# A change to a kernel

A Trainium2 kernel in raw Bass. Each change is traced through the code before it is run; then its result is given, and at the end why.

## The inputs

From the reference program:

~~~python
kernel_name = 'mk_metaformer_d1_conv_nchw1024_r2_1088f7'
~~~

The reference program's inputs, by name, type and shape:

~~~text
x: float32 [4, 512, 24, 24]
L0_conv_global_token: float32 [1, 1, 128]
L0_conv_in_proj_w: float32 [512, 128]
L0_conv_conv_w: float32 [256, 4]
L0_conv_conv_b: float32 [256]
L0_conv_x_proj_w: float32 [40, 256]
L0_conv_dt_proj_w: float32 [256, 8]
L0_conv_dt_proj_b: float32 [256]
L0_conv_A_log: float32 [256, 16]
L0_conv_D: float32 [256]
L0_conv_out_proj_w: float32 [128, 256]
L0_ffn_gate_w: float32 [8, 512]
L0_ffn_w1: float32 [8, 512, 1024]
L0_ffn_w2: float32 [8, 1024, 512]
L0_ffn_w3: float32 [8, 512, 1024]
L0_ffn_sw1: float32 [1, 512, 1024]
L0_ffn_sw2: float32 [1, 1024, 512]
L0_ffn_sw3: float32 [1, 512, 1024]
~~~

## The kernel

This version passes the check below. Parts that the changes do not touch are left out, as marked.

~~~python
import concourse.bass as bass
from concourse import mybir
from contextlib import ExitStack
def kernel_body(nc, x, token, in_w, conv_w, conv_b, xp_w, dtp_w, dtp_b,
                                     A_log, D_skip, out_w, gate_w, w1, w2, w3, sw1, sw2, sw3, out):
    fp32, bf16, i32 = mybir.dt.float32, mybir.dt.bfloat16, mybir.dt.int32
    ALU, ACT, AX = mybir.AluOpType, mybir.ActivationFunctionType, mybir.AxisListType
    ds = bass.ds
    P = 128
    B, C, H, W = x.shape
    R = 2
    RR = R * R
    PIX = H * W
    HALF = in_w.shape[0] // 2 // P
    NS = A_log.shape[1]
    RANK = dtp_w.shape[1]
    TAPS = conv_w.shape[1]
    HIST = TAPS - 1
    JC = 6
    HC = H // JC
    CP = HC * W
    T = CP * RR
    NCH = B * JC
    BC = 2 * NS
    E = gate_w.shape[0]
    I = w1.shape[2]
    IK = I // P
    TOK = B * PIX
    SHT = TOK // P
    RTT = (2 * TOK + E * (P - 1)) // P
    NT = SHT + RTT
    SETW = 3 * I * RR
    SCAN0 = 2 * I * RR
    EPS_C, EPS_T = 1e-6, 1e-5
    RING = 4
    RK = 3 * BC
    SETUP = 7
    TOKEN_DONE = SETUP + 19
    R_CHOSEN = 33
    xrows = nc.dram_tensor("xrows", (NT * P, C), fp32, kind="Internal").ap()
    yrows = nc.dram_tensor("yrows", (NT * P, C), fp32, kind="Internal").ap()
    ctx = ExitStack()
    with ctx:
        def sb(name, shape, dt=fp32):
            return ctx.enter_context(nc.sbuf_tensor(name, shape, dt))
        def sem(name):
            return ctx.enter_context(nc.semaphore(name))
        X = sb("X", [P, B * RR, PIX])
        WALL = sb("WALL", [P, 2 * SETW])
# ... lines 50 to 60 left out
        at = [0]
        def part(n):
            v = WALL[:, SCAN0 + at[0]:SCAN0 + at[0] + n]
            at[0] += n
            assert SCAN0 + at[0] <= 2 * SETW
            return v
        def halves():
            return part(HALF * T).rearrange("p (h t) -> p h t", h=HALF)
        dA = [halves() for _ in range(RING)]
        dBu = [halves() for _ in range(3)]
        hs = [halves() for _ in range(RING)]
        hC = [halves() for _ in range(RING)]
        Cs = [part(T) for _ in range(RING)]
        yd = halves()
        cen, sq, cen2, sq2 = (part(T).rearrange("p (r q) -> p r q", r=RR) for _ in range(4))
        u2 = sb("u2", [P, 2, HALF * T])
        u = [u2[:, k, :].rearrange("p (h t) -> p h t", h=HALF) for k in range(2)]
        z = [sb(f"z{k}", [P, HALF, T]) for k in range(2)]
        dt = [sb(f"dt{k}", [P, HALF, T]) for k in range(2)]
        dtu = [sb(f"dtu{k}", [P, HALF, T]) for k in range(2)]
        seq = [sb(f"seq{k}", [P, HIST + T]) for k in range(2)]
        S = [sb(f"S{k}", [3 * BC, T], bf16) for k in range(2)]
        Rm = sb("Rm", [2 * BC, T])
        dtr = sb("dtr", [RANK, T])
        absx = sb("absx", [P, HALF, T])
        relx = sb("relx", [P, HALF, T])
        expx = sb("expx", [P, HALF, T])
        lnx = sb("lnx", [P, HALF, T])
        onex = sb("onex", [P, HALF, T])
        st = sb("st", [P, 4, CP])
        st2 = sb("st2", [P, 4, CP])
        rows = [sb(f"rows{k}", [CP, C]) for k in range(2)]
        carry = sb("carry", [P, NS, HALF])
        h0 = sb("h0", [P, NS, HALF])
        tokh = sb("tokh", [P, HIST])
        sel = sb("sel", [3 * BC, BC, P], bf16)
        Wu = sb("Wu", [P, HALF, TAPS, P])
        Wz = sb("Wz", [P, HALF, P])
        Wx = sb("Wx", [P, HALF, RK + RANK])
        Wd = sb("Wd", [RANK, HALF, P])
        Wo = sb("Wo", [P, HALF, P])
        cb = sb("cb", [P, HALF])
# ... lines 103 to 105 left out
        def raw(t, lo, n, parts=P):
            return t.rearrange("p h t -> p (h t)")[0:parts, lo:lo + n]
# ... lines 108 to 112 left out
        ow_raw = raw(dBu[1], 16, 256)
        gw_raw = raw(dBu[2], 0, 512, E)
        al_raw = raw(hs[0], 0, HALF * NS).rearrange("p (h k) -> p h k", h=HALF)
        zrow = sb("zrow", [P, P])
        bank = [ctx.enter_context(nc.psum_tensor(f"bank{k}", [P, 512], fp32)) for k in range(8)]
        Yb = [bank[0], bank[1]]
        Bb = [bank[2], bank[3]]
        Cb = bank[4]
        M0, M2, M1 = bank[5], bank[6], bank[7]
        s_in = sem("inputs_loaded")
        s_const = sem("constants_made")
        s_setup = sem("setup_step")
        s_passed = sem("pool_passed_its_waits")
        s_zero = sem("zero_rows_written")
        s_x0, s_x = sem("x_of_image_0_loaded"), sem("x_loaded")
        s_w = sem("expert_weights_loaded")
        f_mean, f_cen, f_sq, f_var, f_ln, f_rsq = (sem("f_" + n) for n in
                                                   "mean centred squared var ln rsqrt".split())
        f_st = sem("f_stat_step")
        f_seq = sem("f_seq_written")
# ... lines 133 to 138 left out
        f_rank = sem("f_rank_copied")
        f_abs = sem("f_abs_relu")
        f_exp = sem("f_exp")
        f_ln1 = sem("f_ln1p")
        f_nd = sem("f_rounding_of_1p")
        f_dt1 = sem("f_dt_small")
        f_dt, f_dtu = sem("f_dt"), sem("f_dtu")
        m_B, m_C = sem("m_B_in_psum"), sem("m_C_in_psum")
        m_dA, m_Cs = sem("m_dA"), sem("m_C_copied")
        m_dBu, m_h = sem("m_dBu"), sem("m_h_scanned")
        m_hC, m_carry = sem("m_hC"), sem("m_carry")
        m_y = sem("m_y_added")
        b_yd, b_ydz, b_ops, b_x = (sem("b_" + n) for n in "y_read gated out_in_psum residual".split())
        b_mean, b_cen, b_sq, b_var, b_ln, b_rsq = (sem("b_" + n) for n in
                                                   "mean centred squared var ln rsqrt".split())
        b_st = sem("b_stat_step")
        b_xn = sem("b_normalised")
        b_tr, b_rows, b_lps, b_log = (sem("b_" + n) for n in
                                      "transposed rows_copied logits_in_psum logits".split())
        b_out = [sem("b_rows_stored0"), sem("b_rows_stored1")]
# ... lines 159 to 178 left out
        def flat(t):
            return t[:, :, :].rearrange("p h t -> p (h t)")
# ... lines 181 to 200 left out
        NLOAD = [0]
        NCONST = 9
        def weights_of(q, ws):
            a, b3, b2 = (sw1[0], sw3[0], sw2[0]) if q == 0 else (w1[q - 1], w3[q - 1], w2[q - 1])
            return ((ws[:, 0:4096].rearrange("p (r i) -> p r i", r=RR), a.rearrange("(c r) i -> c r i", r=RR)),
                    (ws[:, 4096:8192].rearrange("p (r i) -> p r i", r=RR), b3.rearrange("(c r) i -> c r i", r=RR)),
                    (ws[:, 8192:12288].rearrange("p (k n) -> p k n", k=IK), b2.rearrange("(k p) n -> p k n", p=P)))
        def peeled(eng, stop, body):
            body(0)
            with eng.Fori(1, stop) as i:
                body(i)
        def started(i):
            return not (isinstance(i, int) and i == 0)
        block = ctx.enter_context(nc.Block())
        def xchunk(b, j):
            return X[:, ds(b * RR, RR), j * CP:(j + 1) * CP] if not isinstance(b, int) else \
                X[:, b * RR:(b + 1) * RR, j * CP:(j + 1) * CP]
        def batches(eng, body):
            body(0, True, False)
            with eng.Fori(1, B - 1) as b:
                body(b, False, False)
            body(B - 1, False, True)
        @block.sync
        def _(sp):
# ... lines 225 to 241 left out
            def load_x(b, done):
                sp.dma_start(X[:, b * RR:(b + 1) * RR, :].rearrange("p r q -> p (r q)"),
                             x[b].rearrange("(c r) h w -> c (r h w)", r=RR)).then_inc(done, 16)
# ... lines 245 to 248 left out
            for b in range(1, B):
                load_x(b, s_x)
            sp.wait_ge(s_const, NCONST)
            with sp.Fori(SHT, NT) as t:
                sp.dma_start(xrows[ds(t * P, P), :].rearrange("p (r c) -> p r c", r=RR),
                             zrow[:, :].unsqueeze(1).to_broadcast([P, RR, P])).then_inc(s_zero, 16)
            def batch(b, first, last):
                for j in range(JC):
                    g = b * JC + j
                    if first and j == 0:
                        continue
                    sp.wait_ge(b_rows, g)
                    sp.dma_start(xrows[ds((g - 1) * CP, CP), :], rows[(j + 1) % 2][:, :])\
                      .then_inc(b_out[(j + 1) % 2], 16)
            batches(sp, batch)
            sp.wait_ge(b_rows, NCH)
            sp.dma_start(xrows[(NCH - 1) * CP:NCH * CP, :], rows[1][:, :]).then_inc(b_out[1], 16)
            sp.wait_ge(b_out[0], 16 * (NCH // 2))
            sp.wait_ge(b_out[1], 16 * (NCH // 2))
            sp.wait_ge(b_yd, NCH)
            def load_tile(t, k):
                sp.dma_start(xin[k], xrows[ds(t * P, P), :]).then_inc(t_x[k], 16)
            def store_tile(t, k):
                sp.wait_ge(t_y, t + 1)
                sp.dma_start(yrows[ds(t * P, P), :], yout[k]).then_inc(t_out[k], 16)
            def two_tiles(t2):
                for k in range(2):
                    sp.wait_ge(t_xps, 2 * t2 + k + 1)
                    load_tile(2 * t2 + k + 2, k)
                    store_tile(2 * t2 + k, k)
# ... lines 279 to 293 left out
            def load_shared(b):
                for j in range(JC):
                    g = b * JC + j
                    k = j % 2
                    if started(b) or j > 1:
                        sp.wait_ge(c_s, g if j == 0 else g - 1)
                    sp.dma_start(ysh[k], yrows[ds(g * CP, CP), :]).then_inc(c_sh[k], 16)
                sp.wait_ge(c_x, (b + 1) * JC)
                sp.dma_start(out[ds(b, 1), :, :, :].rearrange("a (c r) h w -> c (a r h w)", r=RR),
                             X[:, ds(b * RR, RR), :].rearrange("p r q -> p (r q)")).then_inc(c_out, 16)
            peeled(sp, B, load_shared)
            sp.wait_ge(c_out, 16 * B)
        @block.gpsimd
        def _(pool):
            pool.memset(ident[:, :], 0.0).then_inc(s_const, 1)
            pool.memset(meanw[:, :], 1.0 / C).then_inc(s_const, 1)
            pool.memset(sel[:, :, :], 0.0).then_inc(s_const, 1)
            pool.memset(tri[:, :], 1.0)
            pool.memset(one96[:, :], 1.0)
# ... lines 313 to 316 left out
            pool.affine_select(out=ident[:, :], in_=ident[:, :], compare_op=ALU.not_equal, fill=1.0,
                               base=0, pattern=[[-1, P]], channel_multiplier=1).then_inc(s_const, 1)
            pool.affine_select(out=tri[:, :], in_=tri[:, :], compare_op=ALU.is_gt, fill=0.0,
                               base=0, pattern=[[1, CP]], channel_multiplier=-1)
            pool.affine_select(out=low[:, :, :], in_=low[:, :, :], compare_op=ALU.is_gt, fill=0.0,
                               base=0, pattern=[[1, E], [-1, E]], channel_multiplier=0)
            pool.iota(tileno[:, :], pattern=[[1, RTT]], base=0, channel_multiplier=0)
            for q in range(3):
                if q:
                    pool.wait_ge(s_const, 5 + q)
                pool.affine_select(out=sel[:, :, :], in_=sel[:, :, :], compare_op=ALU.not_equal, fill=1.0,
                                   base=-BC * q, pattern=[[-1, BC], [0, P]], channel_multiplier=1)\
                    .then_inc(s_const, 1)
            pool.memset(carry[:, :, :], 0.0).then_inc(s_const, 1)
            def on_a_count():
                pool.sem_inc(s_passed, 1)
            def softplus_tail(n, g, k):
                if n == 12:
                    pool.wait_ge(f_ln1, g + 1)
                    pool.wait_ge(f_nd, g + 1)
                    if not (isinstance(g, int) and g < 2):
                        pool.wait_ge(m_dA, NS * (g - 1))
                        pool.wait_ge(m_dBu, NS * (g - 1))
                    pool.tensor_tensor(dt[k][:, :, :], lnx[:, :, :], onex[:, :, :], ALU.subtract).then_inc(f_dt1, 1)
                if n == 13:
# ... lines 342 to 347 left out
            def history(g, k, start):
                if not (isinstance(g, int) and g < 2):
                    pool.wait_ge(f_zps, 2 * (g - 1))
                if start:
                    on_a_count()
                    pool.tensor_copy(seq[k][:, 0:HIST], tokh[:, :]).then_inc(f_hist, 1)
                else:
                    pool.wait_ge(f_seq, g)
                    on_a_count()
                    pool.tensor_copy(seq[k][:, 0:HIST], seq[1 - k][:, T:T + HIST]).then_inc(f_hist, 1)
# ... lines 358 to 364 left out
            def batch(b, first, last):
                for j in range(JC):
                    g, k = b * JC + j, j % 2
                    front = not (last and j == JC - 1)
                    front1 = not (last and j >= JC - 2)
                    front0 = not (last and j >= JC - 3)
                    for n in range(NS):
                        i = NS * g + n
                        m = n % RING
                        if front1 and n == 9:
                            history(g + 2, k, j == JC - 2)
                        pool.wait_ge(m_h, i + 1)
                        pool.wait_ge(m_Cs, i + 1)
                        if not (first and j == 0 and n < RING):
                            pool.wait_ge(m_y, i - RING + 1)
                        pool.tensor_tensor(hC[m], hs[m], Cs[m].unsqueeze(1).to_broadcast([P, HALF, T]),
                                           ALU.mult).then_inc(m_hC, 1)
                        pool.tensor_copy(carry[:, n, :], hs[m][:, :, T - 1]).then_inc(m_carry, 1)
                        if front:
                            softplus_tail(n, g + 1, 1 - k)
            batches(pool, batch)
            pool.wait_ge(b_x, NCH)
# ... lines 387 to 392 left out
            def load_rows(g, k):
                pool.dma_start(rows[k][:, :], xrows[ds(g * CP, CP), :]).then_inc(r_ld[k], 16)
            pool.wait_ge(b_out[0], 16 * (NCH // 2))
            pool.wait_ge(b_out[1], 16 * (NCH // 2))
            load_rows(0, 0)
            load_rows(1, 1)
# ... lines 399 to 403 left out
            def scatter(g2):
                for k in range(2):
# ... lines 406 to 414 left out
                    for s in range(2):
                        pool.indirect_dma_start(
                            out=xrows, out_offset=bass.IndirectOffsetOnAxis(ap=ixc[:, s, k:k + 1], axis=0),
                            in_=rows[k][:, :], in_offset=None).then_inc(r_sc[k], 16)
            peeled(pool, NCH // 2, scatter)
            for q in range(2, E + 1):
# ... lines 421 to 433 left out
            def gather(g2):
                for k in range(2):
# ... lines 436 to 443 left out
                    for s, dst in enumerate((y0, y1)):
                        pool.indirect_dma_start(
                            out=dst[k], out_offset=None, in_=yrows,
                            in_offset=bass.IndirectOffsetOnAxis(ap=ixc[:, s, k:k + 1], axis=0)).then_inc(c_g[k], 16)
            peeled(pool, NCH // 2, gather)
        @block.scalar
        def _(sc):
# ... lines 451 to 453 left out
            def silu_u(g, k):
                for e, h in enumerate((1, 0)):
                    sc.wait_ge(f_ups, 2 * g + e + 1)
                    if e == 0 and not (isinstance(g, int) and g < 2):
                        sc.wait_ge(b_yd, g - 1)
                        sc.wait_ge(f_dtu, g - 1)
                    nsc.activation(u[k][:, h, :], (M0, M2)[h][:, 0:T], ACT.Silu, bias=cb[:, h:h + 1])\
                       .then_inc(f_u, 1)
            def silu_z(g, k):
                sc.wait_ge(f_zc, 2 * g + 2)
                nsc.activation(z[k][:, :, :], z[k][:, :, :], ACT.Silu).then_inc(f_z, 1)
            def bc_hi(g, k):
                sc.wait_ge(f_bcps, g + 1)
                if not (isinstance(g, int) and g < 2):
                    sc.wait_ge(m_B, NS * (g - 1))
                    sc.wait_ge(m_C, NS * (g - 1))
                nsc.activation(S[k][:, :], M0[0:3 * BC, 0:T], ACT.Copy).then_inc(f_hi, 1)
                if not (isinstance(g, int) and g < 1):
                    sc.wait_ge(f_dtps, 2 * g)
                nsc.activation(dtr[:, :], M0[RK:RK + RANK, 0:T], ACT.Copy).then_inc(f_rank, 1)
            def bc_mid(g, k):
                sc.wait_ge(f_res, g + 1)
                nsc.activation(S[k][0:2 * BC, :], Rm[:, :], ACT.Copy).then_inc(f_mid, 1)
            def abs_relu(g):
                if not (isinstance(g, int) and g < 1):
                    sc.wait_ge(f_nd, g)
                    sc.wait_ge(f_dt, g)
                for h in range(HALF):
                    sc.wait_ge(f_dtps, 2 * g + h + 1)
                    nsc.activation(absx[:, h, :], (M0, M2)[h][:, 0:T], ACT.Abs, bias=db[:, h:h + 1])
                    nsc.activation(relx[:, h, :], (M0, M2)[h][:, 0:T], ACT.Relu, bias=db[:, h:h + 1])\
                       .then_inc(f_abs, 1)
            def exps(g):
                sc.wait_ge(f_abs, 2 * g + 2)
                nsc.activation(expx[:, :, :], absx[:, :, :], ACT.Exp, scale=-1.0).then_inc(f_exp, 1)
                sc.wait_ge(f_exp, g + 1)
                nsc.activation(onex[:, :, :], expx[:, :, :], ACT.Identity, bias=1.0)
            def ln_of_one_plus(g):
                sc.wait_ge(f_exp, g + 1)
                nsc.activation(lnx[:, :, :], expx[:, :, :], ACT.Ln, bias=1.0).then_inc(f_ln1, 1)
            def square(g, cen_done, sq_done, src, dst, var_done):
                sc.wait_ge(cen_done, g + 1)
                if not (isinstance(g, int) and g < 1):
                    sc.wait_ge(var_done, g)
                nsc.activation(dst, src, ACT.Square).then_inc(sq_done, 1)
            def rsqrt_ln(g, stat, st_sem, ln_sem):
                sc.wait_ge(st_sem, 5 * g + 1)
                nsc.activation(stat[:, 1, :], stat[:, 0, :], ACT.Ln).then_inc(ln_sem, 1)
            def rsqrt_exp(g, stat, ln_sem, rsq_sem):
                sc.wait_ge(ln_sem, g + 1)
                nsc.activation(stat[:, 2, :], stat[:, 1, :], ACT.Exp, scale=-0.5).then_inc(rsq_sem, 1)
            def rows_copy(g, k):
                sc.wait_ge(b_tr, g + 1)
                if not (isinstance(g, int) and g < 2):
                    sc.wait_ge(b_out[k], ((g - k) // 2) * 16 if isinstance(g, int) else (g - k) * 8)
                nsc.activation(rows[k][:, :], M1[0:CP, :], ACT.Copy).then_inc(b_rows, 1)
            def logits(g):
                sc.wait_ge(b_lps, g + 1)
                dst = Lg[:, g, :] if isinstance(g, int) else Lg[:, ds(g, 1), :].rearrange("p a e -> p (a e)")
                nsc.activation(dst, M1[0:CP, 0:E], ACT.Copy).then_inc(b_log, 1)
            sc.wait_ge(s_setup, SETUP + 1)
            for h in range(HALF):
# ... lines 516 to 518 left out
            nsc.activation(S[1][:, 0:1], M0[0:3 * BC, 4:5], ACT.Copy)
            nsc.activation(dtr[:, 0:1], M0[RK:RK + RANK, 4:5], ACT.Copy).then_inc(s_setup, 1)
            sc.wait_ge(s_setup, SETUP + 6)
            nsc.activation(S[1][0:2 * BC, 0:1], Rm[:, 0:1], ACT.Copy).then_inc(s_setup, 1)
            sc.wait_ge(s_setup, SETUP + 9)
            for h in range(HALF):
# ... lines 525 to 544 left out
            def back_piece(n, g, k):
                if n == 9:
                    square(g, b_cen, b_sq, cen2, sq2, b_var)
                if n == 14:
                    rsqrt_ln(g, st2, b_st, b_ln)
                    rsqrt_exp(g, st2, b_ln, b_rsq)
            def late_piece(n, g, k):
                if n == 2:
                    rows_copy(g, k)
                if n == 4:
                    logits(g)
            def batch(b, first, last):
                for j in range(JC):
                    g, k = b * JC + j, j % 2
                    front = not (last and j == JC - 1)
                    front1 = not (last and j >= JC - 2)
                    front0 = not (last and j >= JC - 3)
                    for n in range(NS):
                        i = NS * g + n
                        m = n % RING
                        if n == 0:
                            sc.wait_ge(f_dt, g + 1)
                        if not (first and j == 0 and n < RING):
                            sc.wait_ge(m_h, i - RING + 1)
                        for h in range(HALF):
                            a = nsc.activation(dA[m][:, h, :], dt[k][:, h, :], ACT.Exp, scale=An[:, h, n:n + 1])
                        a.then_inc(m_dA, 1)
                        sc.wait_ge(m_C, i + 1)
                        if not (first and j == 0 and n < RING):
                            sc.wait_ge(m_hC, i - RING + 1)
                        nsc.activation(Cs[m], Cb[:, 0:T], ACT.Copy).then_inc(m_Cs, 1)
                        if not (first and j < 2):
                            late_piece(n, g - 2, k)
                        if n == 5:
                            if front:
                                silu_u(g + 1, 1 - k)
                            silu_z(g, k)
                        if front:
                            if n == 7:
                                bc_hi(g + 1, 1 - k)
                            if n == 9:
                                bc_mid(g + 1, 1 - k)
                            if n == 10:
                                abs_relu(g + 1)
                        if front0 and n == 15:
                            square(g + 3, f_cen, f_sq, cen, sq, f_var)
                        if n == 11:
                            if front:
                                exps(g + 1)
                                ln_of_one_plus(g + 1)
                            if front1:
                                rsqrt_ln(g + 2, st, f_st, f_ln)
                                rsqrt_exp(g + 2, st, f_ln, f_rsq)
                        if not (first and j == 0):
                            back_piece(n, g - 1, 1 - k)
# ... lines 600 to 608 left out
            def xT_copy(t, k):
                sc.wait_ge(t_xps, t + 1)
                nsc.activation(xT[k].rearrange("p r t -> p (r t)"), bank[4][:, :], ACT.Copy).then_inc(t_xT, 1)
            def silu(t, q):
                sc.wait_ge(t_h, 2 * t + q + 1)
                if not (isinstance(t, int) and t == 0):
                    sc.wait_ge(t_act, 2 * t + q - 1)
                nsc.activation(sil[q], bank[q][:, :], ACT.Silu).then_inc(t_silu, 1)
            def y_copy(t, k):
                sc.wait_ge(t_yps, t + 1)
                if not (isinstance(t, int) and t < 2):
                    sc.wait_ge(t_out[k], (t - k) * 8)
                nsc.activation(yout[k], bank[7][:, :], ACT.Copy).then_inc(t_y, 1)
            def tile(t, k, behind, ahead):
                silu(t, 0)
                silu(t, 1)
                if behind:
                    y_copy(t - 1, 1 - k)
                if ahead:
                    xT_copy(t + 1, 1 - k)
# ... lines 629 to 640 left out
        def _(v):
# ... lines 642 to 657 left out
            v.wait_ge(s_setup, SETUP + 5)
            nv.tensor_tensor(Rm[:, 0:1], M0[0:2 * BC, 4:5], S[1][0:2 * BC, 0:1], ALU.subtract).then_inc(s_setup, 1)
            v.wait_ge(s_setup, SETUP + 7)
            nv.tensor_tensor(S[1][0:BC, 0:1], Rm[0:BC, 0:1], S[1][0:BC, 0:1], ALU.subtract).then_inc(s_setup, 1)
            v.wait_ge(s_setup, SETUP + 13)
            nv.scalar_tensor_tensor(out=onex[:, :, 0], in0=onex[:, :, 0], scalar=-1.0, in1=expx[:, :, 0],
# ... lines 664 to 674 left out
            def newton(g, stat, rsq_sem, st_sem, used):
                v.wait_ge(rsq_sem, g + 1)
                if not (isinstance(g, int) and g < 1):
                    v.wait_ge(used, g)
                nv.tensor_tensor(stat[:, 3, :], stat[:, 2, :], stat[:, 2, :], ALU.mult).then_inc(st_sem, 1)
                v.wait_ge(st_sem, 5 * g + 2)
                nv.tensor_tensor(stat[:, 3, :], stat[:, 3, :], stat[:, 0, :], ALU.mult).then_inc(st_sem, 1)
                v.wait_ge(st_sem, 5 * g + 3)
                nv.tensor_scalar(stat[:, 3, :], stat[:, 3, :], -0.5, 1.5, ALU.mult, ALU.add).then_inc(st_sem, 1)
                v.wait_ge(st_sem, 5 * g + 4)
                nv.tensor_tensor(stat[:, 3, :], stat[:, 3, :], stat[:, 2, :], ALU.mult).then_inc(st_sem, 1)
                v.wait_ge(st_sem, 5 * g + 5)
            def centre(g, b, j, mean_sem, done, dst, ps):
                v.wait_ge(mean_sem, g + 1)
                nv.tensor_tensor(dst, xchunk(b, j), ps[:, 0:CP].unsqueeze(1).to_broadcast([P, RR, CP]),
                                 ALU.subtract).then_inc(done, 1)
            def front0_piece(n, g, b, j):
                if n == 13:
                    if not (isinstance(g, int) and g < 1):
                        v.wait_ge(f_seq, g)
                    centre(g, b, j, f_mean, f_cen, cen, M0)
            def front1_piece(n, g, k):
                if n == 2:
                    v.wait_ge(f_var, g + 1)
                    if not (isinstance(g, int) and g < 1):
                        v.wait_ge(f_st, 5 * g)
                    nv.tensor_scalar(st[:, 0, :], M0[:, P:P + CP], EPS_C, None, ALU.add).then_inc(f_st, 1)
                if n == 12:
                    newton(g, st, f_rsq, f_st, f_seq)
# ... lines 704 to 712 left out
            def front2_piece(n, g, k):
                if n in (7, 9):
                    h = (n - 7) // 2
                    v.wait_ge(f_zps, 2 * g + h + 1)
                    if h == 0 and not (isinstance(g, int) and g < 2):
                        v.wait_ge(b_ydz, g - 1)
                    nv.tensor_copy(z[k][:, h, :], M2[:, 0:T]).then_inc(f_zc, 1)
                if n == 7:
                    v.wait_ge(f_hi, g + 1)
                    if not (isinstance(g, int) and g < 1):
                        v.wait_ge(f_mid, g)
                        v.wait_ge(f_lo, g)
                    nv.tensor_tensor(Rm[:, :], M0[0:2 * BC, 0:T], S[k][0:2 * BC, :], ALU.subtract).then_inc(f_res, 1)
                if n == 9:
                    v.wait_ge(f_mid, g + 1)
                    nv.tensor_tensor(S[k][0:BC, :], Rm[0:BC, :], S[k][0:BC, :], ALU.subtract).then_inc(f_lo, 1)
                if n == 12:
                    v.wait_ge(f_ln1, g + 1)
# ... lines 731 to 776 left out
            def batch(b, first, last):
                for j in range(JC):
                    g, k = b * JC + j, j % 2
                    front = not (last and j == JC - 1)
                    front1 = not (last and j >= JC - 2)
                    front0 = not (last and j >= JC - 3)
                    def times_B(n):
                        i = NS * g + n
                        v.wait_ge(m_B, i + 1)
                        if n == 0:
                            v.wait_ge(f_dtu, g + 1)
                        if not (first and j == 0 and n < 3):
                            v.wait_ge(m_h, i - 2)
                        nv.tensor_tensor(dBu[(NS * j + n) % 3], dtu[k][:, :, :],
                                         Bb[n % 2][:, 0:T].unsqueeze(1).to_broadcast([P, HALF, T]),
                                         ALU.mult).then_inc(m_dBu, 1)
                    times_B(0)
                    for n in range(NS):
                        i = NS * g + n
                        m = n % RING
                        if n < NS - 1:
                            times_B(n + 1)
                        v.wait_ge(m_dBu, i + 1)
                        v.wait_ge(m_dA, i + 1)
                        if not (first and j == 0 and n < RING):
                            v.wait_ge(m_hC, i - RING + 1)
                            v.wait_ge(m_carry, i - RING + 1)
                        for h in range(HALF):
                            init = (h0 if j == 0 else carry)[:, n, h:h + 1]
                            last_scan = nv.tensor_tensor_scan(hs[m][:, h, :], dA[m][:, h, :], dBu[(NS * j + n) % 3][:, h, :],
                                                              init, ALU.mult, ALU.add)
                        last_scan.then_inc(m_h, 1)
                        if not (first and j == 0):
                            back_piece(n, g - 1, b if j else b - 1, (j - 1) % JC, 1 - k)
                        if front:
                            front2_piece(n, g + 1, 1 - k)
                        if front1:
                            front1_piece(n, g + 2, k)
                        if front0:
                            front0_piece(n, g + 3, b if j < JC - 3 else b + 1, (j + 3) % JC)
# ... lines 817 to 820 left out
            def link(ins):
                step[0] += 1
                ins.then_inc(r_ch, 1)
                v.wait_ge(r_ch, step[0])
# ... lines 825 to 829 left out
            def g3(t):
                return t.rearrange(ge, e=E)
            def wide(t):
                return t.unsqueeze(2).to_broadcast([CP, NCH, E])
# ... lines 834 to 836 left out
            def softmax_and_greater():
                link(nv.reduce_max(mx, Lv, AX.X))
                link(nv.tensor_tensor(g3(q0), Lv, wide(mx), ALU.subtract))
                v.wait_ge(r_exp, 1)
                link(nv.reduce_sum(mx, g3(q1), AX.X))
                link(nv.reciprocal(mx, mx))
                link(nv.tensor_tensor(g3(q1), g3(q1), wide(mx), ALU.mult))
                for e in range(E):
                    s_e = g3(q1)[:, :, e:e + 1].to_broadcast([CP, NCH, E])
                    link(nv.tensor_tensor(c4[:, :, e, :], g3(q1), s_e, ALU.is_gt))
                link(nv.reduce_sum(g3(q2), c4, AX.X))
            def choose():
                for e in range(E):
                    s_e = g3(q1)[:, :, e:e + 1].to_broadcast([CP, NCH, E])
                    link(nv.tensor_tensor(c4[:, :, e, :], g3(q1), s_e, ALU.is_equal))
                    link(nv.tensor_tensor(c4[:, :, e, :], c4[:, :, e, :],
                                          low[:, e, :].unsqueeze(1).to_broadcast([CP, NCH, E]), ALU.mult))
                link(nv.reduce_sum(g3(q3), c4, AX.X))
                link(nv.tensor_tensor(q2, q2, q3, ALU.add))
                link(nv.tensor_scalar(q3, q2, 1.0, None, ALU.is_le))
            def weights_of_the_two():
                for s in range(2):
                    link(nv.tensor_scalar(q4, q2, float(s), None, ALU.is_equal))
                    link(nv.tensor_tensor(q4, q4, q1, ALU.mult))
                    link(nv.reduce_sum(wgt[:, s, :], g3(q4), AX.X))
                link(nv.tensor_tensor(mx, wgt[:, 0, :], wgt[:, 1, :], ALU.add))
                link(nv.tensor_scalar(mx, mx, 1e-20, None, ALU.add))
                link(nv.reciprocal(mx, mx))
                for s in range(2):
                    link(nv.tensor_tensor(wgt[:, s, :], wgt[:, s, :], mx, ALU.mult))
            def take_counts():
                v.wait_ge(r_ps, 1)
                link(nv.tensor_copy(q3, M0[0:CP, 0:NCH * E]))
                nv.tensor_copy(q0.rearrange(eg, e=E), M2[0:CP, 0:NCH * E].rearrange("p (g e) -> p e g", e=E))\
                  .then_inc(r_cp, 1)
                v.wait_ge(r_cp, 1)
# ... lines 873 to 908 left out
            def gate(t, q):
                v.wait_ge(t_silu, 2 * t + q + 1)
                if not (isinstance(t, int) and t == 0):
                    v.wait_ge(t_aps, 2 * t + q - 1)
                nv.tensor_tensor(act[q], sil[q], bank[2 + q][:, :], ALU.mult).then_inc(t_act, 1)
            def actT_copy(t, q):
                v.wait_ge(t_aps, 2 * t + q + 1)
                if not (isinstance(t, int) and t == 0):
                    v.wait_ge(t_yps, t)
                nv.tensor_copy(actT[q].rearrange("p k t -> p (k t)"), bank[5 + q][:, :]).then_inc(t_aT, 1)
            def tile(t, between=None):
                gate(t, 0)
                gate(t, 1)
                if between:
                    between()
                actT_copy(t, 0)
                actT_copy(t, 1)
# ... lines 926 to 936 left out
            def add_sum(b, j):
                g, k = b * JC + j, j % 2
                v.wait_ge(c_ps, g + 1)
                xv = xchunk(b, j)
                nv.tensor_tensor(xv, xv, bank[k][:, 0:T].rearrange("p (r q) -> p r q", r=RR),
                                 ALU.add).then_inc(c_x, 1)
# ... lines 943 to 962 left out
        def _(pe):
# ... lines 964 to 995 left out
            def front0_piece(n, g, b, j):
                if n == 12:
                    if isinstance(g, int) and g == 1:
                        pe.wait_ge(f_st, 1)
                    elif started(g):
                        pe.wait_ge(f_abs, 2 * (g - 1))
                    for r in range(RR):
                        last = mm(M0[:, 0:CP], meanw[:, :], xchunk(b, j)[:, r, :], start=(r == 0), stop=(r == RR - 1))
                    last.then_inc(f_mean, 1)
            def front1_piece(n, g):
                if n == 1:
                    pe.wait_ge(f_sq, g + 1)
                    for r in range(RR):
                        last = mm(M0[:, P:P + CP], meanw[:, :], sq[:, r, :], start=(r == 0), stop=(r == RR - 1))
                    last.then_inc(f_var, 1)
            def z_product(g, k, h):
                mm(M2[:, 0:T], Wz[:, h, :], seq[k][:, HIST:HIST + T], start=True, stop=True).then_inc(f_zps, 1)
            def front2_piece(n, g, k):
                if n in (0, 1, 3, 4):
# ... lines 1015 to 1033 left out
                    z_product(g, k, 0)
                if n == 8:
                    pe.wait_ge(f_zc, 2 * g + 1)
                    z_product(g, k, 1)
                if n == 9:
                    pe.wait_ge(f_rank, g + 1)
                    pe.wait_ge(f_res, g + 1)
                    pe.wait_ge(f_zc, 2 * g + 2)
                    for h in range(HALF):
                        mm((M0, M2)[h][:, 0:T], Wd[:, h, :], dtr[:, :], start=True, stop=True).then_inc(f_dtps, 1)
            def back_piece(n, g, b, j):
                if n == 6:
                    pe.wait_ge(b_ydz, g + 1)
# ... lines 1047 to 1061 left out
            def late_piece(n, g):
                if n == 1:
                    pe.wait_ge(b_xn, g + 1)
                    for r in range(RR):
                        last = te.transpose(M1[0:CP, r * P:(r + 1) * P], cen2[:, r, :], ident[:, :])
                    last.then_inc(b_tr, 1)
                if n == 3:
                    pe.wait_ge(b_rows, g + 1)
                    for r in range(RR):
                        last = mm(M1[0:CP, 0:E], cen2[:, r, :], gT[:, r, :], start=(r == 0), stop=(r == RR - 1))
                    last.then_inc(b_lps, 1)
# ... lines 1073 to 1078 left out
                    front1_piece(n, g)
            for n in range(NS):
                front2_piece(n, 0, 0)
            for n in range(NS):
                front0_piece(n, 2, 0, 2)
            pe.wait_ge(s_x, 16 * (B - 1))
            def spread(g, k, n, begun=True):
                i = NS * g + n
                if n == 0:
                    pe.wait_ge(f_lo, g + 1)
                if begun:
                    pe.wait_ge(m_dBu, i - 1)
                mm(Bb[n % 2][:, 0:T], sel[:, n, :], S[k][:, :], start=True, stop=True).then_inc(m_B, 1)
                if begun or n:
                    pe.wait_ge(m_Cs, i)
                mm(Cb[:, 0:T], sel[:, NS + n, :], S[k][:, :], start=True, stop=True).then_inc(m_C, 1)
            def add_y(g, n, begun=True):
                pe.wait_ge(m_hC, NS * g + n + 1)
                if n == 0 and begun:
                    pe.wait_ge(b_yd, g)
                for h in range(HALF):
                    last = mm(Yb[h][:, 0:T], ident[:, :], hC[n % RING][:, h, :], start=(n == 0), stop=(n == NS - 1))
                last.then_inc(m_y, 1)
            spread(0, 0, 0, False)
            spread(0, 0, 1, False)
            def batch(b, first, last):
                for j in range(JC):
                    g, k = b * JC + j, j % 2
                    front = not (last and j == JC - 1)
                    front1 = not (last and j >= JC - 2)
                    front0 = not (last and j >= JC - 3)
                    for n in range(NS):
                        if n < NS - 2:
                            spread(g, k, n + 2)
                        elif front:
                            spread(g + 1, 1 - k, n + 2 - NS)
                        if n < 3:
                            if not (first and j == 0):
                                add_y(g - 1, NS - 3 + n)
                        elif n > 3:
                            if n == 4:
                                add_y(g, 0, not (first and j == 0))
                            add_y(g, n - 3)
                        if not (first and j < 2):
                            late_piece(n, g - 2)
                        if front:
                            front2_piece(n, g + 1, 1 - k)
                        if not (first and j == 0):
                            back_piece(n, g - 1, b if j else b - 1, (j - 1) % JC)
                        if front1:
                            front1_piece(n, g + 2)
                        if front0:
                            front0_piece(n, g + 3, b if j < JC - 3 else b + 1, (j + 3) % JC)
# ... lines 1132 to 1140 left out
            def counts():
                pe.wait_ge(r_ch, R_CHOSEN)
                mm(M0[0:CP, 0:NCH * E], tri[:, :], rt[3], start=True, stop=True)
                mm(M2[0:CP, 0:NCH * E], one96[:, :], rt[3], start=True, stop=True).then_inc(r_ps, 1)
            def x_transpose(t, k):
                pe.wait_ge(t_x[k], (t - k) * 8 + 16)
                if not (isinstance(t, int) and t == 0):
                    pe.wait_ge(t_xT, t)
                for r in range(RR):
                    last = te.transpose(bank[4][:, r * P:(r + 1) * P], xin[k][:, r * P:(r + 1) * P], ident[:, :])
                last.then_inc(t_xps, 1)
            def set_of(t, routed):
                return pe.value_load(toff[0:1, ds(t, 1)], min_val=0, max_val=SETW) if routed else 0
            def up(t, k, routed):
                if routed:
                    loaded = pe.value_load(twait[0:1, ds(t, 1)], min_val=48, max_val=48 * (E + 1))
                off = set_of(t, routed)
                pe.wait_ge(s_w, loaded if routed else 48)
# ... lines 1159 to 1168 left out
            def down(t, routed):
                off = set_of(t, routed)
                for q in range(2):
                    pe.wait_ge(t_aT, 2 * t + q + 1)
                if not (isinstance(t, int) and t == 0):
                    pe.wait_ge(t_y, t)
                for c in range(IK):
                    last = mm(bank[7][:, :], actT[c // 4][:, c % 4, :],
                              WALL[:, ds(off + (2 * RR * I + c * C), C)],
                              start=(c == 0), stop=(c == IK - 1))
                last.then_inc(t_yps, 1)
            def act_transpose(t):
                for q in range(2):
                    pe.wait_ge(t_act, 2 * t + q + 1)
                    if not (isinstance(t, int) and t == 0):
                        pe.wait_ge(t_aT, 2 * t + q - 1)
                    for c in range(4):
                        last = te.transpose(bank[5 + q][:, c * P:(c + 1) * P], act[q][:, c * P:(c + 1) * P],
                                            ident[:, :])
                    last.then_inc(t_aps, 1)
            def tile(t, k, routed, behind=True, ahead=True, after_routed=None, with_counts=False):
                up(t, k, routed)
                if ahead:
                    x_transpose(t + 1, 1 - k)
                if behind:
                    down(t - 1, routed if after_routed is None else after_routed)
                if with_counts:
                    pe.wait_ge(t_aT, 2 * t)
                    counts()
                    pe.wait_ge(r_cp, 1)
                act_transpose(t)
# ... lines 1200 to 1215 left out
            def transpose_sums(b):
                for j in range(JC):
                    g, k = b * JC + j, j % 2
                    pe.wait_ge(c_s, g + 1)
                    if started(b) or j > 1:
                        pe.wait_ge(c_x, g if j == 0 else g - 1)
                    for r in range(RR):
                        last = te.transpose(bank[k][:, r * CP:(r + 1) * CP], ysum[k][:, r::RR], ident[0:CP, 0:CP])
                    last.then_inc(c_ps, 1)
            peeled(pe, B, transpose_sums)
_INS = ['x', 'L0_conv_global_token', 'L0_conv_in_proj_w', 'L0_conv_conv_w', 'L0_conv_conv_b', 'L0_conv_x_proj_w',
        'L0_conv_dt_proj_w', 'L0_conv_dt_proj_b', 'L0_conv_A_log', 'L0_conv_D', 'L0_conv_out_proj_w',
        'L0_ffn_gate_w', 'L0_ffn_w1', 'L0_ffn_w2', 'L0_ffn_w3', 'L0_ffn_sw1', 'L0_ffn_sw2', 'L0_ffn_sw3']
def kernel(**inputs):
# ... lines 1230 to 1235 left out
    for name in _INS:
        a = _np.ascontiguousarray(inputs[name])
        arrays[f"in_{name}_dram"] = a
        args.append(nc.dram_tensor(f"in_{name}_dram", a.shape, _mybir.dt.from_np(a.dtype), kind="ExternalInput").ap())
    shape = inputs['x'].shape
    args.append(nc.dram_tensor("out_0_dram", shape, _mybir.dt.float32, kind="ExternalOutput").ap())
# ... lines 1242 to 1245 left out
~~~

## The check

Each version is built for the chip and then run in the instruction-level simulator with its race detector on. The run must end, and the outputs must be finite and agree with the reference within bounds. A version can fail by a data race, a semaphore race, a deadlock, NaN or inf, wrong values, a read of memory that it has not written, or a refusal by the build. The simulator fills memory that was never written with NaN and refuses most reads of bytes that still belong to an earlier tile. The race detector takes semaphore waits and drains, with what follows from them, as order. Queue order serves between TensorE's matmuls and transposes, except in the row-tile case below; on another engine it does not order a compute instruction's write after an earlier compute instruction's read, whatever the distance. It also counts as data races, when nothing orders them, two engines on one PSUM bank and 32-partition quadrant, reads included; two matmuls from different row tiles of one tiling mode into one bank and quadrant; and two Pool instructions in which different Q7 cores both read or both write the same 16 partitions, the cores being counted from each operand's start partition. A wait on an engine's compute instruction covers its earlier compute instructions. Most reads of SBUF or PSUM bytes last written under another tensor's name are refused, padding included.

## Change 1, to the kernel above

~~~diff
--- before.py
+++ after.py
@@ -33,11 +33,13 @@
     SCAN0 = 2 * I * RR
     EPS_C, EPS_T = 1e-6, 1e-5
     RING = 4
+    CG = 2
     RK = 3 * BC
     SETUP = 7
     TOKEN_DONE = SETUP + 19
     R_CHOSEN = 33
     xrows = nc.dram_tensor("xrows", (NT * P, C), fp32, kind="Internal").ap()
+    crows = nc.dram_tensor("crows", (2, NS, T), fp32, kind="Internal").ap()
     yrows = nc.dram_tensor("yrows", (NT * P, C), fp32, kind="Internal").ap()
     ctx = ExitStack()
     with ctx:
@@ -70,7 +72,7 @@
         dBu = [halves() for _ in range(3)]
         hs = [halves() for _ in range(RING)]
         hC = [halves() for _ in range(RING)]
-        Cs = [part(T) for _ in range(RING)]
+        Cs = [part(CG * T).rearrange("p (c t) -> p c t", c=CG) for _ in range(3)]
         yd = halves()
         cen, sq, cen2, sq2 = (part(T).rearrange("p (r q) -> p r q", r=RR) for _ in range(4))
         u2 = sb("u2", [P, 2, HALF * T])
@@ -81,6 +83,7 @@
         seq = [sb(f"seq{k}", [P, HIST + T]) for k in range(2)]
         S = [sb(f"S{k}", [3 * BC, T], bf16) for k in range(2)]
         Rm = sb("Rm", [2 * BC, T])
+        bcrow = sb("bcrow", [BC, T])
         dtr = sb("dtr", [RANK, T])
         absx = sb("absx", [P, HALF, T])
         relx = sb("relx", [P, HALF, T])
@@ -93,7 +96,7 @@
         carry = sb("carry", [P, NS, HALF])
         h0 = sb("h0", [P, NS, HALF])
         tokh = sb("tokh", [P, HIST])
-        sel = sb("sel", [3 * BC, BC, P], bf16)
+        sel = sb("sel", [3 * BC, NS, P], bf16)
         Wu = sb("Wu", [P, HALF, TAPS, P])
         Wz = sb("Wz", [P, HALF, P])
         Wx = sb("Wx", [P, HALF, RK + RANK])
@@ -116,13 +119,13 @@
         zrow = sb("zrow", [P, P])
         bank = [ctx.enter_context(nc.psum_tensor(f"bank{k}", [P, 512], fp32)) for k in range(8)]
         Yb = [bank[0], bank[1]]
-        Bb = [bank[2], bank[3]]
-        Cb = bank[4]
+        Bb = [bank[2], bank[3], bank[4]]
         M0, M2, M1 = bank[5], bank[6], bank[7]
         s_in = sem("inputs_loaded")
         s_const = sem("constants_made")
         s_setup = sem("setup_step")
         s_passed = sem("pool_passed_its_waits")
+        s_sp_passed = sem("sp_passed_its_wait")
         s_zero = sem("zero_rows_written")
         s_x0, s_x = sem("x_of_image_0_loaded"), sem("x_loaded")
         s_w = sem("expert_weights_loaded")
@@ -143,8 +146,10 @@
         f_nd = sem("f_rounding_of_1p")
         f_dt1 = sem("f_dt_small")
         f_dt, f_dtu = sem("f_dt"), sem("f_dtu")
-        m_B, m_C = sem("m_B_in_psum"), sem("m_C_in_psum")
-        m_dA, m_Cs = sem("m_dA"), sem("m_C_copied")
+        m_B = sem("m_B_in_psum")
+        m_dA = sem("m_dA")
+        m_C = [sem("m_C_loaded" + str(r)) for r in range(3)]
+        f_cr, f_cst = sem("f_c_rows_copied"), sem("f_c_rows_stored")
         m_dBu, m_h = sem("m_dBu"), sem("m_h_scanned")
         m_hC, m_carry = sem("m_hC"), sem("m_carry")
         m_y = sem("m_y_added")
@@ -252,17 +257,33 @@
             with sp.Fori(SHT, NT) as t:
                 sp.dma_start(xrows[ds(t * P, P), :].rearrange("p (r c) -> p r c", r=RR),
                              zrow[:, :].unsqueeze(1).to_broadcast([P, RR, P])).then_inc(s_zero, 16)
+            def store_c(g, k):
+                sp.wait_ge(f_cr, g + 1)
+                sp.dma_start(crows[k], bcrow[NS:BC, :]).then_inc(f_cst, 16)
+            def store_rows(g, k):
+                sp.wait_ge(b_rows, g + 1)
+                sp.dma_start(xrows[ds(g * CP, CP), :], rows[k][:, :]).then_inc(b_out[k], 16)
+            store_c(0, 0)
             def batch(b, first, last):
                 for j in range(JC):
-                    g = b * JC + j
-                    if first and j == 0:
-                        continue
-                    sp.wait_ge(b_rows, g)
-                    sp.dma_start(xrows[ds((g - 1) * CP, CP), :], rows[(j + 1) % 2][:, :])\
-                      .then_inc(b_out[(j + 1) % 2], 16)
+                    g, k = b * JC + j, j % 2
+                    for q in range(NS // CG):
+                        G = j * (NS // CG) + q
+                        if q == 0:
+                            sp.wait_ge(f_cst, 16 * (g + 1))
+                            sp.sem_inc(s_sp_passed, 1)
+                        if not (first and G < 3):
+                            sp.wait_ge(m_hC, NS * g + CG * (q - 2))
+                        sp.dma_start(Cs[G % 3][:, :, :].rearrange("p c t -> p (c t)"),
+                                     crows[k, q * CG:(q + 1) * CG, :].rearrange("c t -> (c t)").unsqueeze(0)
+                                     .to_broadcast([P, CG * T])).then_inc(m_C[G % 3], 16)
+                        if q == 4 and not (first and j < 2):
+                            store_rows(g - 2, k)
+                        if q == NS // CG - 2 and not (last and j == JC - 1):
+                            store_c(g + 1, 1 - k)
             batches(sp, batch)
-            sp.wait_ge(b_rows, NCH)
-            sp.dma_start(xrows[(NCH - 1) * CP:NCH * CP, :], rows[1][:, :]).then_inc(b_out[1], 16)
+            store_rows(NCH - 2, 0)
+            store_rows(NCH - 1, 1)
             sp.wait_ge(b_out[0], 16 * (NCH // 2))
             sp.wait_ge(b_out[1], 16 * (NCH // 2))
             sp.wait_ge(b_yd, NCH)
@@ -325,7 +346,7 @@
                 if q:
                     pool.wait_ge(s_const, 5 + q)
                 pool.affine_select(out=sel[:, :, :], in_=sel[:, :, :], compare_op=ALU.not_equal, fill=1.0,
-                                   base=-BC * q, pattern=[[-1, BC], [0, P]], channel_multiplier=1)\
+                                   base=-BC * q, pattern=[[-1, NS], [0, P]], channel_multiplier=1)\
                     .then_inc(s_const, 1)
             pool.memset(carry[:, :, :], 0.0).then_inc(s_const, 1)
             def on_a_count():
@@ -374,10 +395,12 @@
                         if front1 and n == 9:
                             history(g + 2, k, j == JC - 2)
                         pool.wait_ge(m_h, i + 1)
-                        pool.wait_ge(m_Cs, i + 1)
+                        G = (NS * j + n) // CG
+                        if n % CG == 0:
+                            pool.wait_ge(m_C[G % 3], 16 * (b * (NS * JC // CG // 3) + G // 3 + 1))
                         if not (first and j == 0 and n < RING):
                             pool.wait_ge(m_y, i - RING + 1)
-                        pool.tensor_tensor(hC[m], hs[m], Cs[m].unsqueeze(1).to_broadcast([P, HALF, T]),
+                        pool.tensor_tensor(hC[m], hs[m], Cs[G % 3][:, n % CG, :].unsqueeze(1).to_broadcast([P, HALF, T]),
                                            ALU.mult).then_inc(m_hC, 1)
                         pool.tensor_copy(carry[:, n, :], hs[m][:, :, T - 1]).then_inc(m_carry, 1)
                         if front:
@@ -466,8 +489,10 @@
                 sc.wait_ge(f_bcps, g + 1)
                 if not (isinstance(g, int) and g < 2):
                     sc.wait_ge(m_B, NS * (g - 1))
-                    sc.wait_ge(m_C, NS * (g - 1))
                 nsc.activation(S[k][:, :], M0[0:3 * BC, 0:T], ACT.Copy).then_inc(f_hi, 1)
+                if not (isinstance(g, int) and g < 1):
+                    sc.wait_ge(f_cst, 16 * g)
+                nsc.activation(bcrow[:, :], M0[0:BC, 0:T], ACT.Copy).then_inc(f_cr, 1)
                 if not (isinstance(g, int) and g < 1):
                     sc.wait_ge(f_dtps, 2 * g)
                 nsc.activation(dtr[:, :], M0[RK:RK + RANK, 0:T], ACT.Copy).then_inc(f_rank, 1)
@@ -569,10 +594,6 @@
                         for h in range(HALF):
                             a = nsc.activation(dA[m][:, h, :], dt[k][:, h, :], ACT.Exp, scale=An[:, h, n:n + 1])
                         a.then_inc(m_dA, 1)
-                        sc.wait_ge(m_C, i + 1)
-                        if not (first and j == 0 and n < RING):
-                            sc.wait_ge(m_hC, i - RING + 1)
-                        nsc.activation(Cs[m], Cb[:, 0:T], ACT.Copy).then_inc(m_Cs, 1)
                         if not (first and j < 2):
                             late_piece(n, g - 2, k)
                         if n == 5:
@@ -788,7 +809,7 @@
                         if not (first and j == 0 and n < 3):
                             v.wait_ge(m_h, i - 2)
                         nv.tensor_tensor(dBu[(NS * j + n) % 3], dtu[k][:, :, :],
-                                         Bb[n % 2][:, 0:T].unsqueeze(1).to_broadcast([P, HALF, T]),
+                                         Bb[(NS * j + n) % 3][:, 0:T].unsqueeze(1).to_broadcast([P, HALF, T]),
                                          ALU.mult).then_inc(m_dBu, 1)
                     times_B(0)
                     for n in range(NS):
@@ -1037,6 +1058,7 @@
                     z_product(g, k, 1)
                 if n == 9:
                     pe.wait_ge(f_rank, g + 1)
+                    pe.wait_ge(f_cr, g + 1)
                     pe.wait_ge(f_res, g + 1)
                     pe.wait_ge(f_zc, 2 * g + 2)
                     for h in range(HALF):
@@ -1082,16 +1104,13 @@
             for n in range(NS):
                 front0_piece(n, 2, 0, 2)
             pe.wait_ge(s_x, 16 * (B - 1))
-            def spread(g, k, n, begun=True):
+            def spread(g, j, n, begun=True):
                 i = NS * g + n
                 if n == 0:
                     pe.wait_ge(f_lo, g + 1)
                 if begun:
-                    pe.wait_ge(m_dBu, i - 1)
-                mm(Bb[n % 2][:, 0:T], sel[:, n, :], S[k][:, :], start=True, stop=True).then_inc(m_B, 1)
-                if begun or n:
-                    pe.wait_ge(m_Cs, i)
-                mm(Cb[:, 0:T], sel[:, NS + n, :], S[k][:, :], start=True, stop=True).then_inc(m_C, 1)
+                    pe.wait_ge(m_dBu, i - 2)
+                mm(Bb[(NS * j + n) % 3][:, 0:T], sel[:, n, :], S[j % 2][:, :], start=True, stop=True).then_inc(m_B, 1)
             def add_y(g, n, begun=True):
                 pe.wait_ge(m_hC, NS * g + n + 1)
                 if n == 0 and begun:
@@ -1109,9 +1128,9 @@
                     front0 = not (last and j >= JC - 3)
                     for n in range(NS):
                         if n < NS - 2:
-                            spread(g, k, n + 2)
+                            spread(g, j, n + 2, not (first and j == 0 and n == 0))
                         elif front:
-                            spread(g + 1, 1 - k, n + 2 - NS)
+                            spread(g + 1, j + 1, n + 2 - NS)
                         if n < 3:
                             if not (first and j == 0):
                                 add_y(g - 1, NS - 3 + n)
~~~

### Trace

1. The diff, hunk by hunk.
 - Constants: `CG = 2`; a new DRAM tensor `crows` (2, NS, T).
 - `Cs`: four parts of T become three parts of CG*T.
 - New SBUF `bcrow` [BC, T]. `sel` shrinks from BC to NS in its middle dim.
 - `Bb` takes bank[4] as a third bank and `Cb` goes.
 - Semaphores: new `s_sp_passed`, `m_C[0..2]`, `f_cr`, `f_cst`; `m_Cs` goes.
 - SP: `store_c`, `store_rows`, and broadcast loads of `Cs` per group of two states.
 - Pool: `sel` pattern `[-1, NS]`; waits on `m_C[G % 3]`; reads `Cs[G % 3][:, n % CG, :]`.
 - ACT: `bc_hi` loses the `m_C` wait and gains a copy `bcrow <- M0[0:BC]` with `f_cr`; the per-state `Cs` copy goes.
 - DVE: `Bb` index becomes `(NS*j+n) % 3`.
 - PE: a wait on `f_cr` before the `Wd` products; `spread` makes only B, on three banks, waiting `m_dBu >= i - 2`.

2. Sizes. `one96` and `ident[0:CP, 0:CP]` suggest CP=96, so T=384. `ws[:, 0:4096]` with RR=4 gives I=1024, so SETW=12288 and SCAN0=8192. That leaves 24576-8192=16384 words for parts. With HALF=2, `halves()` is 768 words, and there are 4+3+4+4+1=16 of them, 12288 words. `Cs` is 3*768=2304 and the four `cen`/`sq` parts are 1536. The total is 16128, so the `part` assertion holds. `sel` loses 4096 bytes (taking NS=16) and `bcrow` adds 1536, so SBUF use shrinks.

3. `sel`. Does the narrower pattern still select B? The fill goes where p - BC*q - n = 0, for n in 0..15 and q in 0..2, that is rows n, 32+n and 64+n. These are the hi, mid and lo rows of B state n. The index `sel[:, n, :]` stays below NS. It closes.

4. `Bb` on three banks. Spread i writes bank i%3, because NS*JC=96 is a multiple of 3 and the index carries across batches. The bank's previous reader is state i-3, counted done at `m_dBu >= i-2`, and the new wait is exactly that. For the first trips, spreads 0, 1 and 2 use fresh banks without waiting; i=3 waits for 1. The last two states of a chunk call `spread(g + 1, j + 1, ...)`; at j=5 this gives NS*6+n, congruent to n, and `S[6 % 2]`=S[0], both right. It closes.

5. The `Cs` ring. SP writes slot G%3 after `sp.wait_ge(m_hC, NS * g + CG * (q - 2))`. For g=0, q=3 that is 2, so states 0 and 1 of group 0 have been consumed. For g=1, q=0 it is 12: global group 8 replaces group 5, states 10 and 11. That is right. Pool waits `16*(b*16 + G//3 + 1)`: b=0, G=3 gives 32; b=1, G=0 gives 272, the 17th load of slot 0. 48 groups per batch make 16 per slot. Can two loads be in flight on one `m_C[r]`? The next load needs `m_hC` from Pool instructions that come after Pool's own wait for the previous load, so no. The semaphore is well ordered.

6. The round trip through `crows`. `store_c(g)` writes `crows[k]` from `bcrow[NS:BC]`, the C rows. SP waits `f_cst >= 16*(g+1)` before loading, so the bytes have landed; the Trainium skill says that only a full increment means landed data. Is `crows[k]` overwritten while earlier loads still read it? `store_c(g+1)`, issued at q=6 of chunk g, writes slot 1-k, last loaded in chunk g-1. By then SP has waited `m_hC >= NS*g + 8`, so every load of chunk g-1 was consumed by Pool behind its `m_C` wait. It closes.

7. Deadlock. Could SP stall in `store_c(g+1)` while the chunk needs group 7? By then groups 0 to 6 are issued. `bc_hi(g+1)` sits at ACT n=7, needs `f_bcps` and `f_cst >= 16*(g+1)`, and the latter was reached at SP's q=0. Printed PE work near n=7 uses `add_y` up to state 4. Nothing there needs states 14 or 15. `store_rows(g-2, k)` at q=4 waits `b_rows >= g-1`, given by `rows_copy` at ACT n=2 of chunk g. No cycle is visible.

8. `bcrow` reuse: `bc_hi(g)` waits `f_cst >= 16*g`, so the previous store has read it. `store_c` waits `f_cr >= g+1`. The next overwrite of M0 by the `Wd` product waits for `f_cr`. Those orders are complete for PE and SP.

9. The neighbours of the added activation on bank M0. In `bc_hi`:
 `nsc.activation(S[k][:, :], M0[0:3 * BC, 0:T], ACT.Copy).then_inc(f_hi, 1)`
 then `nsc.activation(bcrow[:, :], M0[0:BC, 0:T], ACT.Copy).then_inc(f_cr, 1)`.
 The second reads partitions 0 to 31 of bank 5, quadrant 0, after `f_hi` has been raised. Who else is released by `f_hi`? DVE in `front2_piece`, n=7:
 `v.wait_ge(f_hi, g + 1)` ... `nv.tensor_tensor(Rm[:, :], M0[0:2 * BC, 0:T], S[k][0:2 * BC, :], ALU.subtract)`.
 This reads partitions 0 to 63 of the same bank, quadrants 0 and 1. Is there an order between the two reads?

10. Candidates for an order. DVE's other waits here are `f_zps` for 2g+1, `f_mid >= g` and `f_lo >= g`. The last two concern the previous chunk. DVE has no wait on `f_cr`, and the diff adds one only on PE and SP: PE's is at n=9, after `z_product(g, k, 0)`, and SP's leads to a store. `m_dA` for n=7 is raised by ACT before `bc_hi` in that trip, so it does not cover the copy. `f_rank` would cover it, but its printed PE wait is at n=9, after DVE's n=7 read. In the other direction, the `bcrow` copy waits only on `f_cst`, the earlier chunk's store, and nothing from DVE's `f_res`. Some PE lines between n=4 and n=8 are left out; they are unchanged and cannot name `f_cr`.

11. Was the old neighbour harmless? The old instruction after `f_hi` was the `dtr` copy from `M0[RK:RK + RANK]`, with RK=96, in quadrant 3. DVE's Rm read covers quadrants 0 and 1, so those were disjoint. The new copy is in quadrant 0 and overlaps. The Trainium skill states that ScalarE and VectorE reads of one bank and quadrant at once collide, reads against reads included, and the check counts such a pair as a data race.

12. Timing. For g=1 in the main loop, ACT queues the `bcrow` copy directly behind the S copy that releases DVE, so the two reads really can coincide. The same pair arises for g=0 if the prologue uses the same functions; those lines are partly left out.

13. Weighing. Ring, bank, count, space and deadlock suspicions all closed. The remaining fault is the unordered pair on bank 5, quadrant 0: ACT's `bcrow` copy against DVE's `Rm` subtraction. The order is missing on every schedule and is met in the first chunks, before any output is compared. The forecast is a data race by a PSUM bank conflict.

Verdict before the run: it fails with a data race (chance of passing: 5 in 100).

### Result

The version failed with a data race.

~~~text
PsumBankConflict: PSUM bank conflict (core 0): DVE READ(bank5) and the earlier Activation READ(bank5) both use PSUM bank 5, partitions 0-31, and nothing orders them: the earlier instruction is Activation instruction #23 and engine DVE is only synchronized with Activation instructions through #22.
Prior Instruction I-3080 : ACT Activation out=[dt.float32@bcrow_set:[[384, 32], [1, 384]]] in=[dt.float32@bank5_set:[[512, 32], [1, 384]], 0, 1, 0] func=ActivationFunctionType.Copy  update:S[f_c_rows_copied]++1
Current Instruction I-5350 : DVE TensorTensor wait:S[f_bc_hi]>=1 out=[dt.float32@Rm_set:[[384, 64], [1, 384]]] in=[dt.float32@bank5_set:[[512, 64], [1, 384]], dt.bfloat16@S0_set:[[384, 64], [1, 384]]] op=AluOpType.subtract  update:S[f_bc_residue]++1
~~~

## Trying a fix

Step 9 found this fault and step 10 the missing order. Activation #23 is the `bcrow` copy, which raises `f_c_rows_copied`. DVE's `f_bc_hi` wait covers Activation only through #22, the S copy. Both read bank 5, partitions 0-31. DVE needs a wait on `f_cr`.

~~~diff
--- before.py
+++ after.py
@@ -741,4 +741,5 @@
                 if n == 7:
                     v.wait_ge(f_hi, g + 1)
+                    v.wait_ge(f_cr, g + 1)
                     if not (isinstance(g, int) and g < 1):
                         v.wait_ge(f_mid, g)
~~~

The count `g + 1` on `f_cr` puts the `Rm` subtraction after the `bcrow` copy of the same chunk. The copy waits for `f_cst >= 16 * g`, a store issued in the chunk before DVE's new wait, so no cycle appears. The `dtr` copy stays in quadrant 3. A fault in the ring or in left-out setup lines could still show, but the printed orders close, so passing is likely. Chance of passing: 83 in 100.

The patched version passed the check.

The pass confirms that the wait on `f_cr` orders the two reads; the patched version was not run on a chip. It cures the fault. Only the overlap of the `Rm` subtraction with the `bcrow` copy goes. Issuing the `bcrow` copy before the S copy should also do (not run). The forecast's "a store issued in the chunk before" misses g = 1: `store_c(0, 0)` precedes SP's batches.

## Why change 1 failed

The deciding rule is in the check's text and the Trainium skill's PSUM page: two engines on one bank and quadrant collide, reads against reads included. In the passing kernel, the instruction after the S copy was the `dtr` copy from `M0[RK:RK + RANK]`, which starts at partition 96, another quadrant. By that page, overlapping ScalarE and VectorE reads raise `PSUM_COLLISION` on trn2 and mostly return wrong data, so a chip would be harmed when they overlap (not run).

The trace in hindsight. Step 9 decided it, with step 10 showing that no wait on DVE covers the added copy and step 11 naming the old separation by quadrant. The recounts hold: 16128 words against 16384, `m_hC` 2 and 12, `m_C` 32 and 272, `Bb` reuse at `m_dBu >= i - 2`. Two steps slip without touching the forecast. Step 3 names the rows in reverse: after the later copies into `S[k]`, row n holds lo, 32+n mid and 64+n hi, and the product sums all three. Step 10's list of DVE's waits leaves out `b_ydz` >= g - 1, which is skipped for g < 2 and so gives no order in the first chunk. Step 12 left the first chunk open because the prologue is partly left out; the message, with `f_bc_hi` >= 1, shows that the pair arises there. Step 7 said only that no cycle is visible, and step 2 took CP and HALF by inference; the message's 384-wide operands confirm T, and the patched version's pass settles the deadlock doubt for the simulator.

To carry over. When a PSUM read is added behind an instruction whose semaphore already releases another engine to the same bank, check, quadrant by quadrant, that the other engine's wait covers the added read too or that the added read waits for the other engine's access, even if both only read.
